# A change to a kernel

A Trainium2 kernel in Tile for eight cores. Each change is traced through the code before it is run; then its result is given, and at the end why.

## The inputs

From the reference program:

~~~python
kernel_name = 'mk_adj_preln_d4_adj_64_1405c8'
~~~

The reference program's inputs, by name, type and shape, before any split over the cores:

~~~text
x: bfloat16 [8, 2048, 64]
adj: bfloat16 [2048, 2048]
L0_gnn_embedding: bfloat16 [2048, 16]
L0_gnn_weight: bfloat16 [16, 3, 64, 64]
L0_gnn_bias: bfloat16 [16, 64]
L1_gnn_intervention_value: bfloat16 [1, 64]
L1_gnn_W1: bfloat16 [64, 128]
L1_gnn_b1: bfloat16 [64]
L1_gnn_W2: bfloat16 [64, 64]
L1_gnn_b2: bfloat16 [64]
L2_gnn_w_nl: bfloat16 [64, 2]
L2_gnn_b_nl: bfloat16 [64]
L2_gnn_w_out: bfloat16 [64, 64]
L2_gnn_b_out: bfloat16 [64]
L3_gnn_a: bfloat16 [128, 1]
~~~

## The kernel

This version passes the check below.

~~~python
from concourse import mybir
from concourse.masks import make_identity
BF = mybir.dt.bfloat16
F32 = mybir.dt.float32
A = mybir.AluOpType
AF = mybir.ActivationFunctionType
NT = 16
def input_shard_spec():
    return {"x": (("core_a", "core_b", "hbm"), None, None)}
def kernel(tc, ins, outs):
    nc = tc.nc
    out = outs[0]
    V, S, P, G = nc.vector, nc.scalar, nc.tensor, nc.gpsimd
    adj = ins["adj"]
    with (
        tc.sbuf_pool(name="cst", bufs=1) as cp,
        tc.sbuf_pool(name="work", bufs=1) as wp,
        tc.psum_pool(name="ps", bufs=1) as pp,
    ):
        S.preload_act_table_set("natural_log_exp_and_others")
        adj_cm = tc.sbuf_pool(name="adjp", bufs=1, side="right")
        ap_ = adj_cm.__enter__()
        xs = cp.tile([128, NT, 64], BF, name="xs")
        emb = cp.tile([128, NT, 16], BF, name="emb")
        nc.sync.dma_start(out=emb[:], in_=ins["L0_gnn_embedding"][:, :].rearrange("(t p) d -> p t d", p=128))
        nc.sync.dma_start(out=xs[:], in_=ins["x"][0].rearrange("(t p) c -> p t c", p=128))
        GROUPS = (2, 2, 4, 4, 2, 2)
        atg, where = [], []
        for g, sz in enumerate(GROUPS):
            atg.append(ap_.tile([128, NT, sz * 128], BF, name=f"at{g}"))
            where += [(g, i) for i in range(sz)]
        def at(n, m):
            g, i = where[n]
            return atg[g][:, m, 128 * i:128 * i + 128]
        def load_adj(g):
            n0 = sum(GROUPS[:g])
            nc.sync.dma_start_transpose(out=atg[g][:], in_=adj[n0 * 128:(n0 + GROUPS[g]) * 128, :])
        w0 = cp.tile([128, 3, 8, 64], BF, name="w0")
        wv = ins["L0_gnn_weight"][:, :, :, :].rearrange("(q t) k i o -> t k i q o", t=2)
        def load_w0(k):
            for d2 in range(2):
                nc.sync.dma_start(out=w0[64 * d2:64 * d2 + 64, k], in_=wv[d2, k])
        def ld(dst, src):
            G.dma_start(out=dst, in_=src)
        bias0 = cp.tile([16, 64], BF, name="bias0")
        load_adj(0)
        load_w0(0)
        load_adj(1)
        load_w0(1)
        for g in range(2, 6):
            load_adj(g)
        load_w0(2)
        ident = cp.tile([128, 128], BF, name="ident")
        make_identity(nc, ident[:])
        ld(bias0[:], ins["L0_gnn_bias"][:, :])
        def small_loads():
            w1 = cp.tile([64, 128], BF, name="w1")
            ld(w1[:], ins["L1_gnn_W1"][:, :])
            w2 = cp.tile([64, 64], BF, name="w2")
            ld(w2[:], ins["L1_gnn_W2"][:, :])
            b1r = cp.tile([1, 64], BF, name="b1r")
            ld(b1r[:], ins["L1_gnn_b1"][None, :])
            b2r = cp.tile([1, 64], BF, name="b2r")
            ld(b2r[:], ins["L1_gnn_b2"][None, :])
            b2c = cp.tile([64, 1], BF, name="b2c")
            ld(b2c[:], ins["L1_gnn_b2"][:, None])
            iv = cp.tile([1, 64], BF, name="iv")
            ld(iv[:], ins["L1_gnn_intervention_value"][:, :])
            return w1, w2, b1r, b2r, b2c, iv
        def small_loads2():
            wnl = cp.tile([128, 2], BF, name="wnl")
            bnl = cp.tile([64, 1], BF, name="bnl")
            wout = cp.tile([64, 64], BF, name="wout")
            boutr = cp.tile([1, 64], BF, name="boutr")
            ld(wnl[0:64], ins["L2_gnn_w_nl"][:, :])
            ld(wnl[64:128], ins["L2_gnn_w_nl"][:, :])
            ld(bnl[:], ins["L2_gnn_b_nl"][:, None])
            ld(wout[:], ins["L2_gnn_w_out"][:, :])
            ld(boutr[:], ins["L2_gnn_b_out"][None, :])
            a1d = cp.tile([128, 1], BF, name="a1d")
            a2d = cp.tile([128, 1], BF, name="a2d")
            av = ins["L3_gnn_a"]
            for h in range(2):
                ld(a1d[64 * h:64 * h + 64], av[0:64, :])
                ld(a2d[64 * h:64 * h + 64], av[64:128, :])
            return wnl, bnl, wout, boutr, a1d, a2d
        nhid = cp.tile([128, 128], BF, name="nhid")
        eps = cp.tile([128, 1], F32, name="eps")
        V.memset(eps[:], 1e-5)
        ones = cp.tile([1, 128], BF, name="ones")
        V.memset(ones[:], 1.0)
        onesc = cp.tile([128, 128], BF, name="onesc")
        V.memset(onesc[:], 1.0)
        def ln_stats(src3, n, key, E=None):
            E = E or V
            st = wp.tile([128, n, 6], F32, name=f"st{key}", tag="st", bufs=3)
            for t in range(n):
                V.bn_stats(st[:, t, :], src3[:, t, :])
            m2 = wp.tile([128, n], F32, name=f"m2{key}", tag="m2", bufs=3)
            dd = wp.tile([128, n], F32, name=f"dd{key}", tag="dd", bufs=3)
            vv = wp.tile([128, n], F32, name=f"vv{key}", tag="vv", bufs=3)
            E.tensor_tensor(dd[:], st[:, :, 1], st[:, :, 4], A.subtract)
            E.tensor_tensor(vv[:], st[:, :, 2], st[:, :, 5], A.add)
            if E is V:
                E.tensor_tensor(dd[:], dd[:], dd[:], A.mult)
                E.scalar_tensor_tensor(vv[:], dd[:], 16.0, vv[:], A.mult, A.add)
            else:
                E.tensor_scalar(dd[:], dd[:], 4.0, None, A.mult)
                E.tensor_tensor(dd[:], dd[:], dd[:], A.mult)
                E.tensor_tensor(vv[:], vv[:], dd[:], A.add)
            E.tensor_tensor(m2[:], st[:, :, 1], st[:, :, 4], A.add)
            E.tensor_scalar(m2[:], m2[:], -0.5, None, A.mult)
            return m2, vv, None
        def ln_apply(src3, n, dst3, key, stats, nact):
            m2, vv, _ = stats
            rs = wp.tile([128, n], F32, name=f"rs{key}", tag="rs", bufs=3)
            S.activation(rs[:], vv[:], AF.Ln, bias=eps[:], scale=1.0 / 64)
            S.activation(rs[:], rs[:], AF.Exp, scale=-0.5)
            if nact:
                nm = wp.tile([128, n], F32, name=f"nm{key}", tag="nm", bufs=3)
                G.tensor_tensor(nm[:, 0:nact], m2[:, 0:nact], rs[:, 0:nact], A.mult)
                for t in range(nact):
                    S.activation(dst3[:, t, :], src3[:, t, :], AF.Relu, bias=nm[:, t:t + 1], scale=rs[:, t:t + 1])
            nd = n - nact
            if nd:
                xm = wp.tile([128, nd, 64], F32, name=f"xm{key}", tag="xm", bufs=1)
                V.scalar_tensor_tensor(xm[:], m2[:, nact:n].unsqueeze(2).to_broadcast([128, nd, 64]), 1.0, src3[:, nact:n, :], A.mult, A.add)
                V.scalar_tensor_tensor(dst3[:, nact:n, :], xm[:], 0.0, rs[:, nact:n].unsqueeze(2).to_broadcast([128, nd, 64]), A.max, A.mult)
        def ln_center(x4, h4, key):
            sm = wp.tile([128, 4], F32, name=f"sm{key}", tag="sm", bufs=3)
            V.tensor_reduce(sm[:], x4, mybir.AxisListType.X, A.add)
            xc = wp.tile([128, 4, 64], F32, name=f"xc{key}", tag="xc", bufs=3)
            V.scalar_tensor_tensor(xc[:], sm[:].unsqueeze(2).to_broadcast([128, 4, 64]), -1.0 / 64, x4, A.mult, A.add)
            V.tensor_scalar(h4, xc[:], 0.0, None, A.max)
            return xc
        def ln_rstd(xc, key, on_act):
            ss = wp.tile([128, 4], F32, name=f"ss{key}", tag="ss", bufs=3)
            sq = wp.tile([128, 4, 64], F32, name=f"sq{key}", tag="sq", bufs=2)
            if on_act:
                for t in range(4):
                    S.activation(sq[:, t, :], xc[:, t, :], AF.Square, accum_out=ss[:, t:t + 1])
            else:
                S.activation(sq[:], xc[:], AF.Square)
                V.tensor_reduce(ss[:], sq[:], mybir.AxisListType.X, A.add)
            rs = wp.tile([128, 4], F32, name=f"rs{key}", tag="rs", bufs=3)
            S.activation(rs[:], ss[:], AF.Ln, bias=eps[:], scale=1.0 / 64)
            S.activation(rs[:], rs[:], AF.Exp, scale=-0.5)
            return rs
        def tpb(shape, nm):
            return pp.tile(shape, BF, name=nm, tag="tp", bufs=2)
        def upb(shape, nm):
            return pp.tile(shape, F32, name=nm, tag="up", bufs=2)
        dups = {}
        def dup(src, nm):
            d = dups[nm] = cp.tile([64, 2, 64], BF, name=f"dd_{nm}")
            V.tensor_copy(d[:, 0, :], src)
            V.tensor_copy(d[:, 1, :], src)
        def dup_t(src, nm):
            d = dups[nm]
            t = tpb([128, 64], f"dt_{nm}")
            P.transpose(t[:], d[:].rearrange("p a b -> p (a b)"), ident[0:64, 0:64])
            return t, d
        def fill_bd(b, src):
            S.activation(b[0:64, 0:64], src[0:64, :], AF.Copy)
            S.activation(b[64:128, 64:128], src[64:128, :], AF.Copy)
        BD = {nm: cp.tile([128, 128], BF, name=f"bd_{nm}") for nm in ("u2", "p2", "v", "l2", "s1a", "s1b")}
        bd_u2, bd_p2 = BD["u2"], BD["p2"]
        BD["1"] = bd_1 = cp.tile([128, 2, 2, 64], BF, name="bd_1")
        bd_v, bd_l2, s1w = BD["v"], BD["l2"], [BD["s1a"], BD["s1b"]]
        a2w = cp.tile([128, 2], BF, name="a2w")
        row8, const = {}, {}
        def prep_weights():
            t, _ = dup_t(w1[:, 0:64], "w1a")
            w1aT = cp.tile([64, 64], BF, name="w1aT")
            S.activation(w1aT[:], t[0:64, :], AF.Copy)
            for h in range(2):
                S.activation(bd_1[64 * h:64 * h + 64, h, 1, :], t[64 * h:64 * h + 64, :], AF.Copy)
            t, _ = dup_t(w1[:, 64:128], "w1b")
            w1bT = cp.tile([64, 64], BF, name="w1bT")
            S.activation(w1bT[:], t[0:64, :], AF.Copy)
            for h in range(2):
                S.activation(bd_1[64 * h:64 * h + 64, h, 0, :], t[64 * h:64 * h + 64, :], AF.Copy)
            yield
            t, w2d = dup_t(w2[:], "w2")
            fill_bd(bd_v, t)
            yield
            for bd, rhs, nm in ((bd_u2, w1bT, "u2"), (bd_p2, w1aT, "p2")):
                u = upb([128, 64], f"m_{nm}")
                P.matmul(u[:], w2d[:].rearrange("p a b -> p (a b)"), rhs[:], start=True, stop=True)
                fill_bd(bd, u)
            yield
            t, _ = dup_t(wout[:], "wo")
            woT = cp.tile([64, 64], BF, name="woT")
            S.activation(woT[:], t[0:64, :], AF.Copy)
            sf = cp.tile([128, 1], F32, name="sf")
            V.tensor_tensor(sf[:], wnl[:, 0:1], wnl[:, 1:2], A.add)
            V.tensor_scalar(sf[:], sf[:], float(2.0 ** -0.5), None, A.mult)
            S.activation(bd_l2[0:64, 0:64], t[0:64, :], AF.Copy, scale=sf[0:64])
            S.activation(bd_l2[64:128, 64:128], t[64:128, :], AF.Copy, scale=sf[64:128])
            for h in range(2):
                V.tensor_copy(s1w[h][64 * h:64 * h + 64, :], a1d[64 * h:64 * h + 64, :].to_broadcast([64, 128]))
                V.tensor_copy(a2w[64 * h:64 * h + 64, h:h + 1], a2d[64 * h:64 * h + 64, :])
            yield
            def rep(src):
                return src.unsqueeze(1).to_broadcast([src.shape[0], 8, 64])
            def bias_row(nm, col, mat, row):
                r = cp.tile([1, 8, 64], BF, name=f"row_{nm}")
                row8[nm] = r
                if col is None:
                    V.tensor_copy(r[:], rep(row[:]))
                else:
                    u = upb([1, 64], f"rp_{nm}")
                    P.matmul(u[:], col[:], mat[:], start=True, stop=row is None)
                    if row is not None:
                        P.matmul(u[:], ones[:, 0:1], row[:], start=False, stop=True)
                    V.tensor_copy(r[:], rep(u[:]))
            def replicate(nm, row):
                u = upb([128, 64], f"rep_{nm}")
                P.matmul(u[:], ones[:], row, start=True, stop=True)
                c = cp.tile([128, 64], F32, name=f"rep_{nm}")
                V.tensor_copy(c[:], u[:])
                const[nm] = c
            bias_row("b1", None, None, b1r)
            bias_row("cu", b2c, w1bT, None)
            yield
            bias_row("c1", b2c, w1aT, b1r)
            replicate("cu", row8["cu"][:, 0, :])
            replicate("b2", b2r[:])
            yield
            bias_row("l2", bnl, woT, boutr)
        x1 = wp.tile([128, NT, 64], F32, name="x1", tag="x1")
        x2 = wp.tile([128, NT, 64], F32, name="x2")
        acc = [pp.tile([128, 8, 64], F32, name=f"accA{h}", tag=f"accA{h}") for h in range(2)]
        y2a = [pp.tile([128, 8, 64], F32, name=f"accB{h}", tag=f"accB{h}") for h in range(2)]
        def mm(o, l, r, start=False, stop=False):
            P.matmul(o, l, r, start=start, stop=stop, skip_group_check=True)
        ET = mybir.EngineType
        order_cm = tc.manual_schedule(engines={ET.PE, ET.Activation, ET.DVE, ET.Pool})
        order_cm.__enter__()
        lp_cm = tc.sbuf_pool(name="l0", bufs=1)
        lp = lp_cm.__enter__()
        h0 = lp.tile([128, NT, 2, 64], BF, name="h0")
        embT = lp.tile([16, 2, 1024], BF, name="embT")
        embB = lp.tile([128, 8, 2048], BF, name="embB")
        y1d = lp.tile([128, NT, 2, 64], BF, name="y1d")
        y2d = lp.tile([128, NT, 2, 64], BF, name="y2d")
        erep = {}
        def repeat_emb(b, copy):
            erep[b] = lp.tile([128, 4, 16, 64], BF, name=f"erep{b}", tag="erep", bufs=2)
            copy(erep[b], emb[:, 4 * b:4 * b + 4, :].unsqueeze(3).to_broadcast([128, 4, 16, 64]))
        def copy_va(d, s_):
            V.tensor_copy(d[:, 0:2], s_[:, 0:2])
            S.activation(d[:, 2:4], s_[:, 2:4], AF.Copy)
        def copy_g(d, s_):
            G.tensor_copy(d[:], s_)
        def eb(b, groups, engines):
            for q2, e in zip(groups, engines):
                u = tpb([128, 2, 512], f"eb{b}_{q2}")
                for i in range(2):
                    q = 2 * q2 + i
                    for j in range(4):
                        P.transpose(u[:, i, 128 * j:128 * j + 128], erep[b][:, j, 2 * q:2 * q + 2, :].rearrange("p a b -> p (a b)"), ident[:])
                dst = embB[:, 2 * q2:2 * q2 + 2, 512 * b:512 * b + 512]
                if e == "A":
                    S.activation(dst, u[:], AF.Copy)
                else:
                    V.tensor_copy(dst, u[:])
        feats = (h0, y1d, y2d)
        pend = []
        def C(k, sb, tag="tp"):
            t = pp.tile([128, 256], BF, name=f"t{k}_{sb}", tag=tag, bufs=2)
            for j in range(2):
                P.transpose(t[:, 128 * j:128 * j + 128], feats[k][:, 2 * sb + j].rearrange("p a b -> p (a b)"), ident[:])
            u = lp.tile([128, 8, 256], BF, name=f"u{k}_{sb}", tag="u", bufs=4)
            V.tensor_tensor(u[:], embB[:, :, 256 * sb:256 * sb + 256], t[:].unsqueeze(1).to_broadcast([128, 8, 256]), A.mult)
            def cm():
                for j in range(2):
                    n = 2 * sb + j
                    for q in range(8):
                        mm(acc[n // 8][:, n % 8, :], u[:, q, 128 * j:128 * j + 128], w0[:, k, q, :], stop=k == 2 and q == 7)
            pend.append(cm)
        def F():
            pend.pop(0)()
        def y1(sb):
            y = upb([128, 2, 64], f"y1_{sb}")
            for j in range(2):
                for m in range(NT):
                    P.matmul(y[:, j, :], at(2 * sb + j, m), h0[:, m, 0, :], start=m == 0, stop=m == NT - 1)
            S.activation(y1d[:, 2 * sb:2 * sb + 2], y[:].unsqueeze(2).to_broadcast([128, 2, 2, 64]), AF.Copy)
        def y2(sb, ns=None):
            n0 = 2 * sb
            for n in ns or range(n0 + 2):
                for m in range(n0 + 2):
                    if n >= n0 or m >= n0:
                        mm(y2a[n // 8][:, n % 8, :], at(n, m), y1d[:, m, 0, :])
        def y2_out(b):
            S.activation(y2d[:, 4 * b:4 * b + 4], y2a[b // 2][:, 4 * (b % 2):4 * (b % 2) + 4, :].unsqueeze(2).to_broadcast([128, 4, 2, 64]), AF.Copy, scale=2.0)
        def emb_t(h):
            t = tpb([16, 1024], f"embTp{h}")
            for j in range(8):
                P.transpose(t[:, 128 * j:128 * j + 128], emb[:, 8 * h + j, :], ident[:])
            S.activation(embT[:, h, :], t[:], AF.Copy)
        def ln0(h, st):
            sl = slice(8 * h, 8 * h + 8)
            ln_apply(xs[:, sl, :], 8, h0[:, sl, 0, :], f"l0{h}", st, 0)
            V.tensor_copy(h0[:, sl, 1, :], h0[:, sl, 0, :])
        def init0(h):
            mm(acc[h][:].rearrange("p a b -> p (a b)"), ident[:], xs[:, 8 * h:8 * h + 8, :].rearrange("p a b -> p (a b)"), start=True)
            for j in range(8):
                mm(acc[h][:, j, :], embT[:, h, 128 * j:128 * j + 128], bias0[:])
        def init_y2(h):
            mm(y2a[h][:].rearrange("p a b -> p (a b)"), nhid[:], h0[:, 8 * h:8 * h + 8, 0, :], start=True)
        zero = lp.tile([128, 512], BF, name="zero")
        V.memset(zero[:], 0.0)
        warm = upb([128, 512], "warm")
        for _ in range(7):
            P.matmul(warm[:], zero[:, 0:128], zero[:], start=True, stop=True)
        repeat_emb(0, copy_va)
        repeat_emb(1, copy_g)
        emb_t(0)
        emb_t(1)
        V.tensor_scalar(nhid[:], ident[:], -0.5, None, A.mult)
        st0 = [ln_stats(xs[:, 0:8, :], 8, "l00")]
        init0(0)
        eb(0, (0,), "A")
        ln0(0, st0[0])
        st0.append(ln_stats(xs[:, 8:16, :], 8, "l01"))
        init0(1)
        eb(0, (1, 2), "AA")
        ln0(1, st0[1])
        eb(0, (3,), "A")
        w1, w2, b1r, b2r, b2c, iv = small_loads()
        repeat_emb(2, copy_g)
        eb(1, (0, 1, 2, 3), "AVAV")
        init_y2(0)
        init_y2(1)
        C(0, 0, "up")
        y1(0)
        repeat_emb(3, copy_g)
        wnl, bnl, wout, boutr, a1d, a2d = small_loads2()
        for t in BD.values():
            G.memset(t[:], 0.0)
        G.memset(a2w[:], 0.0)
        C(0, 1, "up")
        eb(2, (0, 1), "AV")
        F()
        C(0, 2, "up")
        eb(2, (2, 3), "AV")
        F()
        y2(0)
        C(0, 3, "up")
        y1(1)
        F()
        eb(3, (0, 1), "AV")
        F()
        C(1, 0, "up")
        eb(3, (2, 3), "AV")
        y2(1)
        C(1, 1)
        y1(2)
        F()
        C(0, 4)
        y1(3)
        F()
        C(0, 5)
        for src, nm in ((w1[:, 0:64], "w1a"), (w1[:, 64:128], "w1b"), (w2[:], "w2")):
            dup(src, nm)
        y2(2)
        F()
        C(1, 2)
        y2(3)
        F()
        C(1, 3)
        W = prep_weights()
        y1(4)
        next(W)
        F()
        C(0, 6)
        next(W)
        y1(5)
        F()
        dup(wout[:], "wo")
        next(W)
        C(0, 7)
        y2(4)
        next(W)
        F()
        C(1, 4)
        next(W)
        y2(5)
        next(W)
        next(W, None)
        F()
        C(1, 5)
        y1(6)
        F()
        F()
        C(1, 6)
        y2(6)
        y1(7)
        F()
        C(1, 7)
        y2(7, range(0, 8))
        y2_out(0)
        y2_out(1)
        y2(7, range(8, 16))
        C(2, 0)
        C(2, 1)
        y2_out(2)
        y2_out(3)
        F()
        v0 = wp.tile([128, NT, 64], BF, name="v0", tag="hh", bufs=2)
        def acc4(b):
            return acc[b // 2][:, 4 * (b % 2):4 * (b % 2) + 4, :]
        x1b = [x1[:, 4 * b:4 * b + 4, :] for b in range(4)]
        lnst = {}
        def LA(b):
            S.activation(x1b[b], acc4(b), AF.Copy)
            lnst[b] = ln_center(x1b[b], v0[:, 4 * b:4 * b + 4, :], f"l1{b}")
            if b == 0:
                V.tensor_copy(v0[0:1, 0, :], iv[:])
        def LB(b):
            lnst[b] = ln_rstd(lnst[b], f"l1{b}", True)
            if b == 0:
                S.activation(lnst[b][0:1, 0:1], ones[0:1, 0:1], AF.Copy)
        def new_banks(which, nm):
            return [pp.tile([128, 8, 64], F32, name=f"{nm}{h}", tag=f"acc{which}{h}") for h in range(2)]
        def new_u(nm):
            return wp.tile([128, NT, 64], BF, name=nm, tag="uu", bufs=2)
        def new_h(nm):
            return wp.tile([128, NT, 64], BF, name=nm, tag="hh", bufs=2)
        def init_banks(banks, row):
            for bank in banks:
                mm(bank[:].rearrange("p a b -> p (a b)"), ones[:], row8[row][:], start=True)
        def app(banks, u, ns, ms):
            for n in ns:
                for m in ms:
                    mm(banks[n // 8][:, n % 8, :], at(n, m), u[:, m, :], stop=m == NT - 1)
        hTq = {}
        def blk(x, b):
            return x[:, 4 * b:4 * b + 4, :]
        def trs(hh, b, nm, copy, nb=1):
            t = tpb([128, 2 * nb, 128], f"tr{nm}{b}")
            for p in range(2 * nb):
                i = 4 * b + 2 * p
                P.transpose(t[:, p, :], hh[:, i:i + 2, :].rearrange("p a b -> p (a b)"), ident[:])
            hTq[b] = wp.tile([128, 2 * nb, 128], BF, name=f"hT{nm}{b}", tag=f"hTq{nb}", bufs=4 if nb == 1 else 2)
            copy(hTq[b][:], t[:])
        def a_copy(d, x):
            S.activation(d, x, AF.Copy)
        def mix(b, bdu, u, evac, nm, nb=1, bdp=None, banks=None):
            us = upb([128, 4 * nb, 64], f"mx{nm}{b}")
            uf = us[:].rearrange("p a b -> p (a b)")
            for p in range(2 * nb):
                mm(uf[:, 128 * p:128 * p + 128], hTq[b][:, p, :], bdu[:], start=True, stop=True)
            evac(u[:, 4 * b:4 * (b + nb), :], us[:])
            if bdp is not None:
                bf = banks[b // 2][:].rearrange("p a b -> p (a b)")
                o = 256 * (b % 2)
                for p in range(2 * nb):
                    mm(bf[:, o + 128 * p:o + 128 * p + 128], hTq[b][:, p, :], bdp[:])
        banks = new_banks("B", "pre1")
        up1 = wp.tile([128, NT, 2, 64], BF, name="up1")
        u = up1[:, :, 0, :]
        init_banks(banks, "b1")
        def trs1(b):
            trs(v0, b, "s1", a_copy)
        def mix1(b):
            us = upb([128, 4, 128], f"mxs1{b}")
            for p in range(2):
                mm(us[:, 2 * p:2 * p + 2, :].rearrange("p a b -> p (a b)"), hTq[b][:, p, :], bd_1[:].rearrange("p a b c -> p (a b c)"), start=True, stop=True)
            for t in range(4):
                S.activation(up1[:, 4 * b + t].rearrange("p a b -> p (a b)"), us[:, t, :], AF.Copy, scale=lnst[b][:, t:t + 1])
        def pre1(b):
            mm(banks[b // 2][:, 4 * (b % 2):4 * (b % 2) + 4, :], ident[:], blk(up1, b)[:, :, 1, :])
        F()
        C(2, 2)
        F()
        LA(0)
        C(2, 3)
        F()
        C(2, 4)
        trs1(0)
        F()
        LB(0)
        LA(1)
        C(2, 5)
        F()
        mix1(0)
        C(2, 6)
        trs1(1)
        F()
        LB(1)
        LA(2)
        pre1(0)
        app(banks, u, range(0, 8), range(0, 4))
        C(2, 7)
        F()
        mix1(1)
        trs1(2)
        F()
        LB(2)
        LA(3)
        app(banks, u, range(8, 16), range(0, 4))
        pre1(1)
        mix1(2)
        app(banks, u, range(0, 8), range(4, 8))
        trs1(3)
        LB(3)
        app(banks, u, range(8, 16), range(4, 8))
        mix1(3)
        pre1(2)
        app(banks, u, range(0, NT), range(8, 12))
        pre1(3)
        lp_cm.__exit__(None, None, None)
        mp_cm = tc.sbuf_pool(name="maskp", bufs=1, reuse_waits="tile")
        mp = mp_cm.__enter__()
        mask = mp.tile([128, NT, 2048], BF, name="mask")
        def make_mask(tiles):
            for n in tiles:
                g, i = where[n]
                V.tensor_scalar(mask[:, :, 128 * n:128 * n + 128], atg[g][:, :, 128 * i:128 * i + 128], 0.5, None, A.is_gt)
        make_mask(range(0, 5))
        x1v = wp.tile([128, NT, 64], F32, name="x1v", tag="x1v")
        G.tensor_tensor(x1v[:], x1[:], const["b2"][:].unsqueeze(1).to_broadcast([128, NT, 64]), A.add)
        def add_cu(d, x):
            V.tensor_tensor(d, x, const["cu"][:].unsqueeze(1).to_broadcast([128, x.shape[1], 64]), A.add)
        def relu_half(bank, hn, half):
            S.activation(hn[:, 8 * half:8 * half + 4, :], bank[:, 0:4, :], AF.Relu)
            V.tensor_scalar(hn[:, 8 * half + 4:8 * half + 8, :], bank[:, 4:8, :], 0.0, None, A.max)
        for step, masks in ((2, range(5, 11)), (3, range(11, 16))):
            ms = range(12, 16) if step == 2 else range(8, 16)
            hn = new_h(f"hs{step}")
            nbanks, nu = new_banks("BA"[step % 2 == 0], f"pre{step}"), new_u(f"u{step}")
            nm = f"s{step}"
            app(banks, u, range(0, 8), ms)
            relu_half(banks[0], hn, 0)
            app(banks, u, range(8, 11), ms)
            init_banks(nbanks, "c1")
            trs(hn, 0, nm, a_copy, 2)
            app(banks, u, range(11, 13), ms)
            mix(0, bd_u2, nu, add_cu, nm, 2, bd_p2, nbanks)
            app(banks, u, range(13, 16), ms)
            relu_half(banks[1], hn, 1)
            app(nbanks, nu, range(0, 4), range(0, 8))
            trs(hn, 2, nm, a_copy, 2)
            app(nbanks, nu, range(4, 8), range(0, 8))
            mix(2, bd_u2, nu, add_cu, nm, 2, bd_p2, nbanks)
            make_mask(masks)
            app(nbanks, nu, range(8, 16), range(0, 8))
            banks, u = nbanks, nu
        h3s, h2 = new_h("hs4"), wp.tile([128, NT, 64], BF, name="h2")
        u2, obanks = new_u("ul2"), new_banks("A", "l2o")
        lnq = {}
        def bank4(bk, b):
            return bk[b // 2][:, 4 * (b % 2):4 * (b % 2) + 4, :]
        def q0(b):
            app(banks, u, range(4 * b, 4 * b + 4), range(8, 16))
            V.tensor_scalar(blk(h3s, b), bank4(banks, b), 0.0, None, A.max)
        def q1(b):
            trs(h3s, b, "sv", a_copy)
        def q2(b):
            def evac(d, x):
                V.tensor_tensor(d, x, blk(x1v, b), A.add)
            mix(b, bd_v, x2, evac, "sv")
            lnq[b] = ln_center(blk(x2, b), blk(h2, b), f"l2{b}")
        def q3(b):
            trs(h2, b, "s4", a_copy)
            lnq[b] = ln_rstd(lnq[b], f"l2{b}", False)
        def q4(b):
            def evac(d, x):
                V.tensor_tensor(d, x, lnq[b][:].unsqueeze(2).to_broadcast([128, 4, 64]), A.mult)
            mix(b, bd_l2, u2, evac, "s4")
        def q5(b):
            app(obanks, u2, range(NT), range(4 * b, 4 * b + 4))
        stages = (q0, q1, q2, q3, q4)
        for t in range(8):
            for k in range(4, -1, -1):
                if 0 <= t - k < 4:
                    stages[k](t - k)
            if t == 2:
                init_banks(obanks, "l2")
            if t in (5, 6, 7):
                q5(t - 5)
        h3 = new_h("h3")
        x3 = wp.tile([128, NT, 64], F32, name="x3", tag="x1v")
        rB = mp.tile([128, NT, 128], BF, name="rB")
        s2p = pp.tile([128, NT], F32, name="s2p", tag="accB0")
        hsp = pp.tile([128, 64], F32, name="hsp", tag="accB1")
        tj, ntj, pj, qj = [wp.tile([128, NT], F32, name=nm) for nm in ("tj", "ntj", "pj", "qj")]
        hp = wp.tile([128, NT, 65], BF, name="hp")
        hq = wp.tile([128, NT, 65], BF, name="hq")
        def r0(b):
            app(obanks, u2, range(4 * b, 4 * b + 4), range(12, 16))
        def r1(b):
            x = blk(x3, b)
            V.tensor_tensor(x, bank4(obanks, b), blk(x2, b), A.add)
            st = wp.tile([128, 4, 6], F32, name=f"stl3{b}", tag="st", bufs=3)
            for t in range(4):
                V.bn_stats(st[:, t, :], x[:, t, :])
            m2, dd, vv, rs = [wp.tile([128, 4], F32, name=f"{nm}l3{b}", tag=nm, bufs=3) for nm in ("m2", "dd", "vv", "rs")]
            V.tensor_tensor(dd[:], st[:, :, 1], st[:, :, 4], A.subtract)
            V.tensor_tensor(vv[:], st[:, :, 2], st[:, :, 5], A.add)
            V.tensor_tensor(dd[:], dd[:], dd[:], A.mult)
            V.tensor_tensor(m2[:], st[:, :, 1], st[:, :, 4], A.add)
            V.scalar_tensor_tensor(vv[:], dd[:], 16.0, vv[:], A.mult, A.add)
            S.activation(rs[:], vv[:], AF.Ln, bias=eps[:], scale=1.0 / 64)
            S.activation(rs[:], rs[:], AF.Exp, scale=-0.5)
            xm = wp.tile([128, 4, 64], F32, name=f"xml3{b}", tag="xc", bufs=3)
            V.scalar_tensor_tensor(xm[:], m2[:].unsqueeze(2).to_broadcast([128, 4, 64]), -0.5, x, A.mult, A.add)
            lnq[b] = (xm, rs)
        def r2(b):
            xm, rs = lnq[b]
            V.scalar_tensor_tensor(blk(h3, b), xm[:], 0.0, rs[:].unsqueeze(2).to_broadcast([128, 4, 64]), A.max, A.mult)
        def r3(b):
            trs(h3, b, "s5", a_copy)
        def r4(b):
            c = slice(4 * b, 4 * b + 4)
            s1 = upb([128, 2, 2, 128], f"s1_{b}")
            for t in range(2):
                P.matmul(s1[:, t].rearrange("p a b -> p (a b)"), s1w[t][:], hTq[b][:].rearrange("p a b -> p (a b)"), start=True, stop=True)
            for p in range(2):
                P.matmul(s2p[:, 4 * b + 2 * p:4 * b + 2 * p + 2], hTq[b][:, p, :], a2w[:], start=True, stop=True, skip_group_check=True)
            S.activation(rB[:, c, :].rearrange("p (a t) n -> p t a n", t=2), s1[:], AF.Exp, scale=0.8)
            S.activation(tj[:, c], s2p[:, c], AF.Exp, scale=-0.8)
            S.activation(pj[:, c], s2p[:, c], AF.Exp)
            S.activation(qj[:, c], s2p[:, c], AF.Exp, scale=0.2)
            V.tensor_scalar(ntj[:, c], tj[:, c], -1.0, None, A.mult)
        def r5(b):
            c = slice(4 * b, 4 * b + 4)
            for hx, w in ((hp, pj), (hq, qj)):
                G.tensor_tensor(hx[:, c, 0:64], blk(h3, b), w[:, c].unsqueeze(2).to_broadcast([128, 4, 64]), A.mult)
                G.tensor_copy(hx[:, c, 64:65], w[:, c].unsqueeze(2))
        def hsum(b):
            for m in range(4 * b, 4 * b + 4):
                mm(hsp[:], onesc[:], h3[:, m, :], start=m == 0, stop=m == NT - 1)
        for b in range(4):
            r0(b)
        stages = (r1, r2, r3, r4, r5)
        for t in range(8):
            for k in range(5):
                if 0 <= t - k < 4:
                    stages[k](t - k)
        for b in range(4):
            hsum(b)
        TINY = float(2.0 ** -100)
        er = wp.tile([1, 4, 65], BF, name="er")
        V.tensor_scalar(er[:, :, 0:64], hsp[0:1, :].unsqueeze(1).to_broadcast([1, 4, 64]), TINY, None, A.mult)
        V.memset(er[:, :, 64:65], 2048.0 * TINY)
        x3m = wp.tile([128, NT, 64], F32, name="x3m", tag="x1")
        G.tensor_scalar(x3m[:], x3[:], -1.0, None, A.add)
        x3d = tc.dram_tile((2048, 64), F32, name="x3_rows")
        nc.sync.dma_start(out=x3d[:, :].rearrange("(t p) c -> p t c", p=128), in_=x3m[:])
        adj_cm.__exit__(None, None, None)
        at_cm = tc.sbuf_pool(name="attp", bufs=1, side="right", reuse_waits="tile")
        atp = at_cm.__enter__()
        x3r = atp.tile([128, 2, 8, 64], F32, name="x3r")
        for h in range(2):
            nc.sync.dma_start(out=x3r[:, h], in_=x3d[1024 * h:1024 * h + 1024, :].rearrange("(p c) d -> p c d", c=8))
        o4 = atp.tile([128, NT, 64], BF, name="o4")
        recv = [atp.tile([128, 8, 8, 64], BF, name=f"recv{h}") for h in range(2)]
        qtag = ["accA0", "accA1", "accB0", "accB1"]
        nb = [pp.tile([128, 4, 65], F32, name=f"nb{q}", tag=qtag[q]) for q in range(4)]
        KIND = ("SV", "VG", "SV", "VV", "SV", "SV", "VG", "SV", "VV", "SV", "VG", "SV", "SV", "VG", "VV", "SV")
        COST = {"V": (0.45, 0.65), "S": (1.05, 0.0), "G": (0.0, 2.2)}
        free = {"V": 0.0, "S": 0.0, "G": 0.0}
        emit = []
        def add(t, f):
            emit.append((t, len(emit), f))
        def att_chunk(half, m):
            a, e = KIND[m]
            t0 = free[a]
            t1 = free[a] = t0 + COST[a][0]
            t2 = max(free[e], t1 + 0.15)
            t3 = free[e] = t2 + COST[e][1]
            pt = atp.tile([128, 1024], BF, name=f"pt{half}_{m}", tag="pt", bufs=10)
            rr = rB[:, 8 * half:8 * half + 8, :].rearrange("p a b -> p (a b)")
            mk = mask[:, m, 1024 * half:1024 * half + 1024]
            def rows(x, c):
                return x.rearrange("j (p c) -> j c p", c=8)[:, c, :]
            def make():
                if a == "V":
                    V.tensor_scalar(pt[:], rr, tj[:, m:m + 1], None, A.max)
                else:
                    S.activation(pt[:], rr, AF.Relu, bias=ntj[:, m:m + 1])
            def masked():
                (V if e == "V" else G).tensor_tensor(pt[:], pt[:], mk, A.mult)
            def use():
                for c in range(8):
                    o = nb[2 * half + c // 4][:, c % 4, :]
                    if a == "S":
                        mm(o, rows(mk, c), hq[:, m, :])
                    mm(o, rows(pt[:], c), hp[:, m, :])
            add(t0, make)
            add(t2, masked)
            add(t3, use)
            return t3
        def att_init(half):
            for q in (2 * half, 2 * half + 1):
                mm(nb[q][:].rearrange("p a b -> p (a b)"), ones[:], er[:].rearrange("p a b -> p (a b)"), start=True)
        def att_out(q):
            sl = slice(4 * q, 4 * q + 4)
            rd = wp.tile([128, 4, 1], F32, name=f"rd{q}", tag="rd", bufs=2)
            V.reciprocal(rd[:], nb[q][:, :, 64:65])
            z = wp.tile([128, 4, 64], F32, name=f"z{q}", tag="z", bufs=2)
            V.tensor_tensor(z[:], nb[q][:, :, 0:64], rd[:].to_broadcast([128, 4, 64]), A.mult)
            e = wp.tile([128, 4, 64], F32, name=f"e{q}", tag="e", bufs=2)
            S.activation(e[:], z[:], AF.Exp)
            V.scalar_tensor_tensor(z[:], z[:], 0.0, x3r[:, q // 2, 4 * (q % 2):4 * (q % 2) + 4, :], A.max, A.add)
            V.scalar_tensor_tensor(o4[:, sl, :], e[:], 1.0, z[:], A.min, A.add)
        def send(h):
            with tc.collective(replica_groups=[list(range(8))], shared_outs=[recv[h][:]], sems=1) as cc:
                inc = cc.remote_dma_broadcast_einops(
                    recv[h][:].rearrange("p r t c -> p r (t c)"),
                    o4[:, 8 * h:8 * h + 8, :].rearrange("p t c -> p (t c)"),
                    remote_sem=cc.sems[0], repeat="R p f -> S p R f")
                cc.wait_inc(cc.sems[0], inc, acquire=[recv[h][:]])
            nc.sync.dma_start(out=out[:, 1024 * h:1024 * h + 1024, :].rearrange("r (p c) d -> p r (c d)", c=8),
                              in_=recv[h][:].rearrange("p r c d -> p r (c d)"))
        att_init(0)
        att_init(1)
        done = max([att_chunk(0, m) for m in range(NT)])
        done2 = max([att_chunk(1, m) for m in range(NT)])
        add(done + 0.7, lambda: (att_out(0), att_out(1)))
        add(done2 + 0.7, lambda: (att_out(2), att_out(3)))
        add(done + 4.0, lambda: send(0))
        for _, _, f in sorted(emit, key=lambda e: e[:2]):
            f()
        send(1)
        order_cm.__exit__(None, None, None)
        at_cm.__exit__(None, None, None)
        mp_cm.__exit__(None, None, None)
~~~

## The check

Each version is built for the chip and then run in the instruction-level simulator with its race detector on. The run must end, and the outputs must be finite and agree with the reference within bounds. A version can fail by a data race, a semaphore race, a deadlock, NaN or inf, wrong values, a read of memory that it has not written, or a refusal by the build. The simulator fills memory that was never written with NaN and refuses most reads of bytes that still belong to an earlier tile. Tile gives a tile its slot at its first write; tiles of one tag take their slots in the order in which the code first writes them, while other ready work may be reordered; a deadlock over slots is found when the kernel is built. The race detector takes semaphore waits and drains, with what follows from them, as order. Queue order serves between TensorE's matmuls and transposes, except in the row-tile case below; on another engine it does not order a compute instruction's write after an earlier compute instruction's read, whatever the distance. It also counts as data races, when nothing orders them, two engines on one PSUM bank and 32-partition quadrant, reads included; two matmuls from different row tiles of one tiling mode into one bank and quadrant; and two Pool instructions in which different Q7 cores both read or both write the same 16 partitions, the cores being counted from each operand's start partition. A wait on an engine's compute instruction covers its earlier compute instructions. Most reads of SBUF or PSUM bytes last written under another tensor's name are refused, padding included.

## Change 1, to the kernel above

~~~diff
--- before.py
+++ after.py
@@ -214,18 +214,18 @@
                     if row is not None:
                         P.matmul(u[:], ones[:, 0:1], row[:], start=False, stop=True)
                     V.tensor_copy(r[:], rep(u[:]))
-            def replicate(nm, row):
+            def replicate(nm, row, off):
                 u = upb([128, 64], f"rep_{nm}")
                 P.matmul(u[:], ones[:], row, start=True, stop=True)
                 c = cp.tile([128, 64], F32, name=f"rep_{nm}")
-                V.tensor_copy(c[:], u[:])
+                V.tensor_scalar(c[:], u[:], off, None, A.add)
                 const[nm] = c
             bias_row("b1", None, None, b1r)
             bias_row("cu", b2c, w1bT, None)
             yield
             bias_row("c1", b2c, w1aT, b1r)
-            replicate("cu", row8["cu"][:, 0, :])
-            replicate("b2", b2r[:])
+            replicate("cu", row8["cu"][:, 0, :], 0.0)
+            replicate("b2m", b2r[:], -1.0)
             yield
             bias_row("l2", bnl, woT, boutr)
         x1 = wp.tile([128, NT, 64], F32, name="x1", tag="x1")
@@ -522,7 +522,7 @@
                 V.tensor_scalar(mask[:, :, 128 * n:128 * n + 128], atg[g][:, :, 128 * i:128 * i + 128], 0.5, None, A.is_gt)
         make_mask(range(0, 5))
         x1v = wp.tile([128, NT, 64], F32, name="x1v", tag="x1v")
-        G.tensor_tensor(x1v[:], x1[:], const["b2"][:].unsqueeze(1).to_broadcast([128, NT, 64]), A.add)
+        G.tensor_tensor(x1v[:], x1[:], const["b2m"][:].unsqueeze(1).to_broadcast([128, NT, 64]), A.add)
         def add_cu(d, x):
             V.tensor_tensor(d, x, const["cu"][:].unsqueeze(1).to_broadcast([128, x.shape[1], 64]), A.add)
         def relu_half(bank, hn, half):
@@ -625,7 +625,7 @@
             S.activation(tj[:, c], s2p[:, c], AF.Exp, scale=-0.8)
             S.activation(pj[:, c], s2p[:, c], AF.Exp)
             S.activation(qj[:, c], s2p[:, c], AF.Exp, scale=0.2)
-            V.tensor_scalar(ntj[:, c], tj[:, c], -1.0, None, A.mult)
+            G.tensor_scalar(ntj[:, c], tj[:, c], -1.0, None, A.mult)
         def r5(b):
             c = slice(4 * b, 4 * b + 4)
             for hx, w in ((hp, pj), (hq, qj)):
@@ -636,21 +636,20 @@
                 mm(hsp[:], onesc[:], h3[:, m, :], start=m == 0, stop=m == NT - 1)
         for b in range(4):
             r0(b)
-        stages = (r1, r2, r3, r4, r5)
         for t in range(8):
-            for k in range(5):
+            for k, stage in ((2, r3), (3, r4), (4, r5), (0, r1), (1, r2)):
                 if 0 <= t - k < 4:
-                    stages[k](t - k)
+                    stage(t - k)
         for b in range(4):
             hsum(b)
         TINY = float(2.0 ** -100)
         er = wp.tile([1, 4, 65], BF, name="er")
-        V.tensor_scalar(er[:, :, 0:64], hsp[0:1, :].unsqueeze(1).to_broadcast([1, 4, 64]), TINY, None, A.mult)
-        V.memset(er[:, :, 64:65], 2048.0 * TINY)
-        x3m = wp.tile([128, NT, 64], F32, name="x3m", tag="x1")
-        G.tensor_scalar(x3m[:], x3[:], -1.0, None, A.add)
+        def empty_rows():
+            V.tensor_scalar(er[:, :, 0:64], hsp[0:1, :].unsqueeze(1).to_broadcast([1, 4, 64]), TINY, None, A.mult)
+            V.memset(er[:, :, 64:65], 2048.0 * TINY)
+        V.memset(er[:], 0.0)
         x3d = tc.dram_tile((2048, 64), F32, name="x3_rows")
-        nc.sync.dma_start(out=x3d[:, :].rearrange("(t p) c -> p t c", p=128), in_=x3m[:])
+        nc.sync.dma_start(out=x3d[:, :].rearrange("(t p) c -> p t c", p=128), in_=x3[:])
         adj_cm.__exit__(None, None, None)
         at_cm = tc.sbuf_pool(name="attp", bufs=1, side="right", reuse_waits="tile")
         atp = at_cm.__enter__()
@@ -698,16 +697,28 @@
         def att_init(half):
             for q in (2 * half, 2 * half + 1):
                 mm(nb[q][:].rearrange("p a b -> p (a b)"), ones[:], er[:].rearrange("p a b -> p (a b)"), start=True)
-        def att_out(q):
-            sl = slice(4 * q, 4 * q + 4)
+        def att_empty(half):
+            for q in (2 * half, 2 * half + 1):
+                mm(nb[q][:].rearrange("p a b -> p (a b)"), ones[:], er[:].rearrange("p a b -> p (a b)"))
+        zs = {}
+        def out_a(q):
             rd = wp.tile([128, 4, 1], F32, name=f"rd{q}", tag="rd", bufs=2)
             V.reciprocal(rd[:], nb[q][:, :, 64:65])
             z = wp.tile([128, 4, 64], F32, name=f"z{q}", tag="z", bufs=2)
             V.tensor_tensor(z[:], nb[q][:, :, 0:64], rd[:].to_broadcast([128, 4, 64]), A.mult)
             e = wp.tile([128, 4, 64], F32, name=f"e{q}", tag="e", bufs=2)
             S.activation(e[:], z[:], AF.Exp)
+            zs[q] = (z, e)
+        def out_b(q):
+            z, e = zs[q]
             V.scalar_tensor_tensor(z[:], z[:], 0.0, x3r[:, q // 2, 4 * (q % 2):4 * (q % 2) + 4, :], A.max, A.add)
-            V.scalar_tensor_tensor(o4[:, sl, :], e[:], 1.0, z[:], A.min, A.add)
+        def out_c(q):
+            z, e = zs[q]
+            V.scalar_tensor_tensor(o4[:, 4 * q:4 * q + 4, :], e[:], 1.0, z[:], A.min, A.add)
+        def att_out(half):
+            for f in (out_a, out_b, out_c):
+                for q in (2 * half, 2 * half + 1):
+                    f(q)
         def send(h):
             with tc.collective(replica_groups=[list(range(8))], shared_outs=[recv[h][:]], sems=1) as cc:
                 inc = cc.remote_dma_broadcast_einops(
@@ -718,12 +729,15 @@
             nc.sync.dma_start(out=out[:, 1024 * h:1024 * h + 1024, :].rearrange("r (p c) d -> p r (c d)", c=8),
                               in_=recv[h][:].rearrange("p r c d -> p r (c d)"))
         att_init(0)
-        att_init(1)
+        add(4.0, lambda: att_init(1))
         done = max([att_chunk(0, m) for m in range(NT)])
         done2 = max([att_chunk(1, m) for m in range(NT)])
-        add(done + 0.7, lambda: (att_out(0), att_out(1)))
-        add(done2 + 0.7, lambda: (att_out(2), att_out(3)))
-        add(done + 4.0, lambda: send(0))
+        add(3.0, empty_rows)
+        add(done, lambda: att_empty(0))
+        add(done2, lambda: att_empty(1))
+        add(done + 2.5, lambda: att_out(0))
+        add(done2 + 2.5, lambda: att_out(1))
+        add(done + 5.0, lambda: send(0))
         for _, _, f in sorted(emit, key=lambda e: e[:2]):
             f()
         send(1)
~~~

### Trace

1. The hunks in order.
 - `replicate` gains `off`. Its copy becomes `V.tensor_scalar(c[:], u[:], off, None, A.add)`, and constant "b2" becomes "b2m" with -1.0.
 - `x1v` on Pool reads `const["b2m"]`.
 - `ntj` moves from V to G.
 - The r-stage loop runs r3, r4, r5, r1, r2 in each trip.
 - `er` is zeroed at once. Its real values move into `empty_rows`. `x3m` (tag x1) disappears and the DMA stores `x3`.
 - `att_empty` is added, and `att_out` splits into out_a, out_b and out_c over two q's.
 - The emission list puts `att_init(1)` at 4.0, `empty_rows` at 3.0, `att_empty` at done and done2, `att_out` at +2.5 and `send(0)` at +5.0.

2. `replicate`: the input `u` is one fp32 PSUM tile, the output `c` is fp32 SBUF, and the scalar is an immediate. The Trainium skill's PSUM page lets VectorE read PSUM and limits it to one PSUM tensor input; here there is one. The only other reader of the old key was the `x1v` line, and that now says "b2m". `const["cu"]` gets +0.0, which leaves its value unchanged. Closed.

3. Is the -1 carried correctly? `x1v = x1 + b2 - 1`, and q2's evac gives x2 = true x2 - 1. `ln_center` adds -sum/64, so xc, h2 and the Square sums do not see the shift. r1 forms `x3 = obanks + x2`, hence true x3 - 1. `bn_stats` enters through the difference of the two means, the two M2 terms, and `xm = x - mean`, so h3 is also unshifted. The last use is x3r in `max(z,0) + x3r`, then `min(e,1) + that`: ELU plus x3 needs exactly one -1. The removed `G.tensor_scalar(x3m[:], x3[:], -1.0, ...)` was its former source, so it is applied once and not twice.

4. The store of x3: `in_=x3[:]` reads the tag "x1v" slot. All four blocks are written by r1(0..3) before the line, under the name x3. No later tile takes tag x1v, so nothing overwrites the bytes during the DMA. x1's slot simply has no successor. Space does not grow: the only new tile name replaces another of the same size.

5. `ntj` on Pool: `tj` and `ntj` are fp32 SBUF [128,4] slices, with no PSUM operand. Both start at partition 0, so core k handles 16k to 16k+15, as in r5's Pool operations. The reader is `S.activation(pt[:], rr, AF.Relu, bias=ntj[:, m:m + 1])`, a tracked dependency from Pool to ACT. Columns 4b to 4b+3 are written once each. No conflict arises.

6. Stage order by hand. t=0: r1(0). t=1: r1(1), r2(0). t=2: r3(0), r1(2), r2(1). t=3: r3(1), r4(0), r1(3), r2(2). t=4: r3(2), r4(1), r5(0), r2(3). t=7: r5(3). Each r3(b) follows r2(b) by one trip, r4(b) follows r3(b), and r5(b) follows r4(b). Tags rs and xc have 3 buffers; at t=2, r1(2) takes the third slot while only block 1's pair still awaits r2. r1(3) takes block 0's slots, which r2(0) finished at t=1. hTq1 has 4 slots, one per b. Could queues form a cycle? ACT's copy in r3(b) waits for PE, which waits for r2(b) on V, which waits for r1(b)'s Exp on ACT, emitted two trips earlier. Every edge points backwards in emission.

7. Emission times. S has 9 chunks at 1.05, so 9.45. V has 9×0.65 + 4×0.45 + 3×1.10 = 10.95 plus idle time. Half 0 therefore ends at about 11 or later, and half 1's first uses start well above 9. `att_init(1)` at 4.0 thus precedes every half 1 matmul, and its `start=True` cannot wipe a partial sum. `empty_rows` at 3.0 precedes `att_empty(0)` at done. At equal t the index breaks the tie, and the chunk uses were added earlier.

8. Which `er` does each matmul read? `V.memset(er[:], 0.0)` precedes `att_init(0)`, so banks 0 and 1 start at zero. `empty_rows` then rewrites `er` at 3.0; Tile tracks that write against PE's earlier reads. At 4.0 `att_init(1)` already sees the real rows, and `att_empty(1)` adds them again, so half 1 gets twice `er`. Is that a wrong value? Numerator TINY·hsum and denominator 2048·TINY = 2^-89 double together, so an empty row still gets hsum/2048. In an ordinary row both terms are negligible beside sums of exponentials. Half 0 gets them once. Both ratios hold.

9. Does `att_empty` accumulate? It calls `mm` with start False over [128,260] fp32, 1040 bytes in one bank. `att_init` set the bits over the same 260 columns, and no other `start=True` hits these banks afterwards. The PSUM page says a matmul without `first_mm` adds where the bit is set. An empty row holds exact zeros until then, and reciprocal runs only at done+2.5. No division by zero follows.

10. PSUM slots: nb[2] and nb[3] use accB0 and accB1, after s2p and hsp. hsp's reader moved to `empty_rows` at 3.0, but nb[3] is first written at 4.0. PE waits there for V. Could V be stuck before 3.0 on a pt slot whose release lies behind `att_init(1)` on PE? Makes below 3.0 are m=0, 2, 4 on S (0, 1.05, 2.10) and m=1 on V (m=0's masked multiply ends at 1.85, so t0=1.85), plus little else, far fewer than 10 buffers. No cycle. While V reads hsp in accB1, PE writes only accA banks.

11. `att_out`: out_a(0) and out_a(1) take both slots of rd, z and e. out_b and out_c finish before out_a(2) at done2+2.5. V's in-place z in out_b follows ACT's read of z, which is tracked as before. `send(0)` at done+5.0 follows `att_out(0)` at done+2.5, so o4's first eight tiles are written; `att_out(1)` writes tiles 8 to 15 only.

12. Weighing: the riskiest access is the late rewrite of `er` between the two inits, with hsp's moved read before its bank passes to nb[3]. `add(3.0, empty_rows)` ahead of `add(4.0, lambda: att_init(1))` closes the bank question, and the common factor in numerator and denominator closes the value question. Nothing found is left open; the forecast is a pass.

Verdict before the run: it passes the check (chance of passing: 90 in 100).

### Result

The version passed the check.

## Why change 1 passed

A near version deadlocked:

~~~text
concourse.bass_interp.DeadlockException: Deadlock detected!
Tile nb3_3170 (needed by I-3174, InstMatmult from kernel.py::236) is waiting for a slot of tag 'accB1' of pool 'ps' (bufs=1); all of that tag's slots are held by hsp_2908.
If the tiles on a line above must be live at the same time, raise bufs= for their tag or give some of them another tag.
Core 0, ins I-3210, InstMatmult from kernel.py::236 deadlocked waiting for instruction I-3174, InstMatmult from kernel.py::236 to start in instruction I-3210
Core 0, ins I-3211, InstMatmult from kernel.py::236 deadlocked waiting for instruction I-3210, InstMatmult from kernel.py::236 to start in instruction I-3211
[cut]
~~~

From that version to this one:

~~~diff
--- before.py
+++ after.py
@@ -730,5 +730,5 @@
                               in_=recv[h][:].rearrange("p r c d -> p r (c d)"))
         att_init(0)
-        att_init(1)
+        add(4.0, lambda: att_init(1))
         done = max([att_chunk(0, m) for m in range(NT)])
         done2 = max([att_chunk(1, m) for m in range(NT)])
~~~

The rule comes from the message and the tag: "accB1" has one slot, so `nb[3]` cannot be written until `hsp` has had its last read. Change 1 moved that read into `empty_rows`, on the line that writes `er` from `hsp[0:1, :]`.

`att_init` reads `er` and makes the first write of `nb[2]` and `nb[3]`. The near version called `att_init(1)` directly, ahead of the sorted emission. Its matmul into `nb[3]`, I-3174, then needs the slot "held by hsp_2908", which only `empty_rows` frees. But `empty_rows` rewrites `er`, so it must follow the earlier reads of `er`, I-3174 among them. That closes a cycle. The second half of it is likely: the message names the slot holder, not the wait on `er`. I-3210 and I-3211 are matmuls that wait behind I-3174.

`add(4.0, lambda: att_init(1))`, with `add(3.0, empty_rows)`, puts the read of `hsp` first. The only matmuls that `empty_rows` must then follow on `er` are those of `att_init(0)`, which use "accA0" and "accA1". Half 1 starts from the real `er` and `att_empty(1)` adds it again; numerator and denominator both double, so the ratio holds.

In the kernel before change 1, `hsp` was read before either `att_init` was called.

On a chip. No chip run of this version is shown, and a pass in the simulator leaves that open.

The trace in hindsight. Step 10 decided it: it put `empty_rows` at 3.0 ahead of `nb[3]`'s first write at 4.0 and looked for a cycle. It looked through the pt slots, not through `er`. Step 8 named the tracked write of `er` without joining the two.

Step 9 is false in "An empty row holds exact zeros until then": in half 1 `att_init(1)` has already written the real `er`, as step 8 says. Step 10's list "m=0, 2, 4 on S" and "m=1 on V" leaves out m=3, whose make is at 2.95; that gives five makes, still under 10 buffers.

The pass settles the doubts over slots and values in the simulator.

To carry over. When the last read of a tile in a one-slot tag is postponed, check that it is still emitted before the slot's next first write; if it is emitted after it, the postponed instruction must not have to wait for that next writer or for work queued behind it, as it does when it overwrites an operand which that next writer reads.
